# A change to a kernel

A Trainium2 kernel in Tile for eight cores. Each change is traced through the code before it is run; then its result is given, and at the end why.

## The inputs

From the reference program:

~~~python
kernel_name = 'mk_perceiver_d1_seqx_r8_67f90d'
~~~

The reference program's inputs, by name, type and shape, before any split over the cores:

~~~text
x: bfloat16 [128, 32, 128]
ctx_1024: bfloat16 [128, 257, 128]
fside_SxS2_0: bfloat16 [32, 257]
L0_attn_Wq: bfloat16 [128, 128]
L0_attn_bq: bfloat16 [128]
L0_attn_Wk: bfloat16 [128, 128]
L0_attn_bk: bfloat16 [128]
L0_attn_Wv: bfloat16 [128, 128]
L0_attn_bv: bfloat16 [128]
L0_attn_Wo: bfloat16 [128, 128]
L0_attn_bo: bfloat16 [128]
L0_ffn_gate_w: bfloat16 [128, 8]
L0_ffn_w1: bfloat16 [8, 128, 256]
L0_ffn_b1: bfloat16 [8, 256]
L0_ffn_w2: bfloat16 [8, 256, 128]
L0_ffn_b2: bfloat16 [8, 128]
L0_ffn_ln_g: bfloat16 [8, 128]
L0_ffn_ln_b: bfloat16 [8, 128]
~~~

## The kernel

This version passes the check below. Lines that stand in the diff are not repeated here, as marked.

~~~python
# ... lines 1 to 3 stand in the diff
import concourse.tile as tile
from concourse import mybir
BF = mybir.dt.bfloat16
F32 = mybir.dt.float32
AF = mybir.ActivationFunctionType
ALU = mybir.AluOpType
AX = mybir.AxisListType
NB = 16
L = 32
S = 257
D = 128
H = 16
E = 8
NTB = 4
SCALE = 1.0 / float(np.sqrt(8.0))
def input_shard_spec():
    sh = ("core_a", "core_b", "hbm")
    return {"x": (sh, None, None), "ctx_1024": (sh, None, None)}
def _consts():
    p = np.arange(128)
    cols = {}
    cols["I"] = np.eye(128)
    blk8 = ((p[:, None] % 64) // 8 == np.arange(8)[None, :]).astype(np.float32)
    cols["blk8x"] = np.repeat(blk8[:, :, None], 32, axis=2).reshape(128, 256)
    blk4 = ((p[:, None] % 32) // 8 == np.arange(4)[None, :]).astype(np.float32)
    cols["blk4x"] = np.repeat(blk4[:, :, None], 32, axis=2).reshape(128, 128)
    cols["R4"] = (p[:, None] == 32 * np.arange(4)[None, :]).astype(np.float32)
    cols["ones"] = np.ones((128, 128))
    n_first = sum(v.shape[1] for v in cols.values())
    rep = np.zeros((128, 4, 4, 32))
    for b in range(4):
        for r in range(4):
            rep[32 * b + np.arange(32), b, r, np.arange(32)] = 1
    cols["Irep"] = rep.reshape(128, 512)
    n = np.arange(32)[None, :]
    m = (p % 32)[:, None]
    delta = (n - m).astype(np.float64)
    cols["decay"] = np.where(delta < 0, 0.0, np.maximum(delta, 1.0) ** -0.25)
    cols["maskV"] = (p[:, None] // 32 == (np.arange(32) // 8)[None, :]).astype(np.float32)
    cols["hsel"] = np.tile((p[:, None] // 32 == np.arange(4)[None, :]).astype(np.float32), (1, 16))
    cols["C"] = np.eye(128) - 1.0 / 128
    off, o = {}, 0
    arrs = []
    for k, v in cols.items():
        off[k] = (o, v.shape[1])
        o += v.shape[1]
# ... lines 50 to 69 stand in the diff
    cdram = nc.inline_tensor(carr, name="consts")
    xflat = x[:, :, :].flatten_outer_dims()
    oflat = out[:, :, :].flatten_outer_dims()
    with tc.sbuf_pool(name="const", bufs=1) as cp, tc.sbuf_pool(name="work", bufs=3) as wp, \
            tc.sbuf_pool(name="big", bufs=4) as bp, tc.psum_pool(name="ps", bufs=1) as pp:
        K = cp.tile([128, carr.shape[1]], BF, name="K")
        def k(name, lo=0, hi=None, n=128):
            o, w = coff[name]
            return K[0:n, o + lo:o + (w if hi is None else hi)]
        xs = cp.tile([128, NTB, D], BF, name="xs")
        V = cp.tile([128, NB, 2, D], BF, name="V")
        Vt = cp.tile([16, D], BF, name="Vt")
        Vz = cp.tile([128, NB, D], BF, name="Vz")
        fst = cp.tile([32, S], BF, name="fst")
        Wq = cp.tile([128, D], BF, name="Wq")
        Wk = cp.tile([128, D], BF, name="Wk")
        Wv = cp.tile([128, D], BF, name="Wv")
        Wo = cp.tile([128, D], BF, name="Wo")
        brow = cp.tile([128, 4, D], BF, name="brow")
        gw = cp.tile([128, E], BF, name="gw")
        w1 = cp.tile([128, E, 2 * D], BF, name="w1")
        b1 = cp.tile([128, E, 2 * D], BF, name="b1")
        w2 = cp.tile([128, E, 2, D], BF, name="w2")
        b2 = cp.tile([1, E, D], BF, name="b2")
        b2z = cp.tile([128, E, D], BF, name="b2z")
# ... lines 95 to 106 stand in the diff
                out=V[:, b0:b1_, :, :],
# ... lines 108 to 132 stand in the diff
        If32 = cp.tile([128, 128], F32, name="If32")
        gwf = cp.tile([128, E], F32, name="gwf")
        x1 = cp.tile([128, NTB, D], F32, name="x1")
        x2 = cp.tile([128, NTB, D], F32, name="x2")
        xtT = cp.tile([128, NTB, D], BF, name="xtT")
        wE = cp.tile([128, NTB, E], F32, name="wE")
        wET = cp.tile([128, NTB, D], BF, name="wET")
        mT = cp.tile([128, 2, L], BF, name="mT")
        m256 = cp.tile([128, L], BF, name="m256")
        KT = cp.tile([128, NB, 2, 128], BF, name="KT")
        KTt = cp.tile([128, 16], BF, name="KTt")
        qT = cp.tile([128, NTB, 128], BF, name="qT")
        Qb = cp.tile([128, NB, 8, L], BF, name="Qb")
        w2c = cp.tile([128, E, 2, D], BF, name="w2c")
        VbX = cp.tile([128, NTB, 4, 4, 36], BF, name="VbX")
        osb = cp.tile([128, NTB, D], BF, name="osb")
        every = cp.tile([128, 8, NTB, D], BF, name="every")
        def psb(name, shape, dt_, tag):
            return pp.tile(shape, dt_, name=name, tag=tag, bufs={"s": 3, "nd": 3, "b": 2}[tag])
        def ln_stats(src, tag):
            st = wp.tile([128, 6], F32, name="st" + tag, tag="st" + tag)
            mv = wp.tile([128, 2], F32, name="mv" + tag, tag="mv" + tag)
            rs = wp.tile([128, 1], F32, name="rs" + tag, tag="rs" + tag)
            ev.bn_stats(st[:], src)
            ev.bn_aggr(mv[:], st[:])
            eg.tensor_scalar(rs[:], mv[:, 1:2], 1e-5, None, ALU.add)
            eg.tensor_tensor(rs[:], rs[:], pw[:, 0:1], ALU.pow)
            return mv, rs
        def layernorm(src, dst, tag):
            mv, rs = ln_stats(src, tag)
# ... lines 163 to 171 stand in the diff
            mv = wp.tile([128, 4, 2], F32, name="mvq%d" % ts[0], bufs=1)
            rs = wp.tile([128, 4], F32, name="rsq%d" % ts[0], bufs=1)
            for i, t in enumerate(ts):
                st = wp.tile([128, 6], F32, name="stq")
                ev.bn_stats(st[:], xs[:, t, :])
                ev.bn_aggr(mv[:, i, :], st[:])
            eg.tensor_scalar(rs[:, 0:n], mv[:, 0:n, 1], 1e-5, None, ALU.add)
            eg.tensor_tensor(rs[:, 0:n], rs[:, 0:n], pw[:, 0:n], ALU.pow)
            return [(t, mv[:, i, 0:1], rs[:, i:i + 1]) for i, t in enumerate(ts)]
        def q_build(t, mean, rstd, eng):
            xq = wp.tile([128, D], BF, name="xq")
            ev.tensor_scalar(xq[:], xs[:, t, :], mean, rstd, ALU.subtract, ALU.mult)
            pq = psb("pq", [128, 128], BF, "b")
            et.transpose(pq[:], xq[:], I)
            ev.tensor_copy(qT[:, t, :], pq[:])
            for jj in range(2):
                eng.tensor_tensor(
                    Qb[:, 4 * t + 2 * jj:4 * t + 2 * jj + 2, :, :],
                    qT[:, t, 64 * jj:64 * jj + 64].rearrange("p (b l) -> p b l", b=2).unsqueeze(2).to_broadcast([128, 2, 8, L]),
# ... lines 191 to 216 stand in the diff
                pst = psb("pst", [128, 512], F32, "s")
# ... lines 218 to 281 stand in the diff
            for h4 in range(4):
                et.matmul(po[:, 128 + h4:144:4], lhsT=dn[:, h4, :, :].rearrange("p b l -> p (b l)"), rhs=k("R4"), start=True, stop=True)
            for h4 in range(4):
                et.matmul(po[:, 0:128], lhsT=nm[:, h4, :, :].rearrange("p b l -> p (b l)"), rhs=I, start=(h4 == 0), stop=(h4 == 3))
            rd = wp.tile([128, H], F32, name="rd")
            ev.reciprocal(rd[:], po[:, 128:144])
            o1 = wp.tile([128, H, 8], F32, name="o1")
# ... lines 289 to 310 stand in the diff
                et.matmul(pqk[:, i, :], lhsT=brow[:, i, :], rhs=ones, start=False, stop=True)
# ... lines 312 to 322 stand in the diff
                et.matmul(pv[:, j, :], lhsT=ones, rhs=brow[:, 2, :], start=False, stop=True)
# ... lines 324 to 330 stand in the diff
            for g2 in range(2):
                for j in range(4):
                    for r in range(2):
# ... lines 334 to 345 stand in the diff
                    et.matmul(pnd[32 * j:32 * j + 32, g, :], lhsT=ED[:, g, j, :], rhs=VbX[:, t, j, g, :], start=True, stop=True, tile_position=(0, 32 * j))
            rdb = wp.tile([128, 4, 4], F32, name="rdb")
            ev.reciprocal(rdb[:], pnd[:, :, 32:36])
            o2 = wp.tile([128, 4, 4, 8], BF, name="o2")
# ... lines 350 to 373 stand in the diff
            ev.tensor_copy(sc[:], pg[:])
            mx = wp.tile([128, 8], F32, name="mx")
            ev.max(mx[:], sc[:])
            dl = wp.tile([128, 1], F32, name="dl")
            ev.tensor_tensor(dl[:], mx[:, 0:1], mx[:, 1:2], ALU.subtract)
            th = wp.tile([128, 1], F32, name="th")
            ea.activation(th[:], dl[:], AF.Tanh, scale=0.5)
            a_ = wp.tile([128, 1], F32, name="a_")
            ev.tensor_scalar(a_[:], th[:], -0.5, 0.5, ALU.mult, ALU.add)
            m1 = wp.tile([128, E], F32, name="m1")
            ev.tensor_scalar(m1[:], sc[:], mx[:, 0:1], th[:], ALU.is_ge, ALU.mult)
            m2 = wp.tile([128, E], F32, name="m2")
# ... lines 386 to 395 stand in the diff
                ph = psb("ph", [128, 2, 2, 128], F32, "s")
                for ee in range(2):
                    e = 2 * e2 + ee
                    for c in range(2):
# ... lines 400 to 407 stand in the diff
                pz = psb("pz", [128, 4, D], F32, "nd")
                et.matmul(pz[:], lhsT=xtT[:, t, :], rhs=k("C").unsqueeze(1).to_broadcast([128, 4, 128]), start=True, stop=False)
                et.matmul(pz[:], lhsT=ones, rhs=b2z[:, es, :], start=False, stop=False)
                for e4 in range(4):
                    e = 4 * hf + e4
                    for c in range(2):
                        et.matmul(pz[:, e4, :], lhsT=hT[:, e, c, :], rhs=w2c[:, e, c, :], start=False, stop=(e4 == 3 and c == 1))
                sq = wp.tile([128, 4, D], BF, name="sq")
# ... lines 416 to 454 stand in the diff
                inc = cc.remote_dma_broadcast_einops(every[:, :, t0:t1], osb[:, t0:t1, :], remote_sem=recv, repeat="R p t d -> S p R t d")
# ... lines 456 to 503 stand in the diff
~~~

## The check

Each version is built for the chip and then run in the instruction-level simulator with its race detector on. The run must end, and the outputs must be finite and agree with the reference within bounds. A version can fail by a data race, a semaphore race, a deadlock, NaN or inf, wrong values, a read of memory that it has not written, or a refusal by the build. The simulator fills memory that was never written with NaN and refuses most reads of bytes that still belong to an earlier tile. Tile gives a tile its slot at its first write; tiles of one tag take their slots in the order in which the code first writes them, while other ready work may be reordered; a deadlock over slots is found when the kernel is built.

## Change 1, to the kernel above

~~~diff
--- before.py
+++ after.py
@@ -1,3 +1,4 @@
+import heapq
 import numpy as np
 import ml_dtypes
 import concourse.bass as bass
@@ -50,20 +51,16 @@
         arrs.append(v.astype(np.float32))
     return np.concatenate(arrs, axis=1).astype(ml_dtypes.bfloat16), off, n_first
 class Pin:
-    def __init__(self, tc, eng, name, on):
-        self.tc, self.eng, self.name, self.on = tc, eng, name, on
+    def __init__(self, tc, eng):
+        self.tc, self.eng = tc, eng
     def __getattr__(self, attr):
         f = getattr(self.eng, attr)
         def g(*a, **k):
-            r = f(*a, **k)
-            if self.name in self.on:
-                self.tc.keep_in_program_order(r)
-            return r
+            return self.tc.keep_in_program_order(f(*a, **k))
         return g
 def kernel(tc, ins, outs):
     nc = tc.nc
-    on = set()
-    ev, ea, eg, et = (Pin(tc, getattr(nc, n), n, on) for n in ("vector", "scalar", "gpsimd", "tensor"))
+    ev, ea, eg, et, es_ = (Pin(tc, getattr(nc, n)) for n in ("vector", "scalar", "gpsimd", "tensor", "sync"))
     x, ctx, fs = ins["x"], ins["ctx_1024"], ins["fside_SxS2_0"]
     out = outs[0]
     carr, coff, nfirst = _consts()
@@ -95,12 +92,11 @@
         lng = cp.tile([128, E, D], BF, name="lng")
         lnb = cp.tile([128, D], BF, name="lnb")
         wEb = cp.tile([128, NTB, 128], BF, name="wEb")
-        on.update(("vector", "gpsimd"))
         ev.memset(Vz[:], 0.0)
         pw = cp.tile([128, E], F32, name="pw")
         eg.memset(pw[:], -0.5)
         xr = xflat.rearrange("(t p) d -> p t d", p=128)
-        nc.sync.dma_start(out=xs[:, 0], in_=xr[:, 0])
+        es_.dma_start(out=xs[:, 0], in_=xr[:, 0])
         ea.dma_start(out=K[:, 0:nfirst], in_=cdram[:, 0:nfirst])
         def load_ctx(eng, b0, b1_):
             eng.dma_start(
@@ -108,25 +104,25 @@
                 in_=ctx[b0:b1_, 0:256, :].rearrange("b (p c) d -> p b c d", c=2),
             )
         load_ctx(ea, 0, 2)
-        load_ctx(nc.sync, 2, 4)
-        nc.sync.dma_start(out=fst[:], in_=fs[:, :])
-        nc.sync.dma_start(out=Vt[:], in_=ctx[:, 256, :])
-        nc.sync.dma_start(out=xs[:, 1:], in_=xr[:, 1:])
-        load_ctx(nc.sync, 4, 8)
-        load_ctx(nc.sync, 8, 12)
+        load_ctx(es_, 2, 4)
+        es_.dma_start(out=fst[:], in_=fs[:, :])
+        es_.dma_start(out=Vt[:], in_=ctx[:, 256, :])
+        es_.dma_start(out=xs[:, 1:], in_=xr[:, 1:])
+        load_ctx(es_, 4, 8)
+        load_ctx(es_, 8, 12)
         for j in range(4):
-            nc.sync.dma_start(out=Vz[32 * j:32 * j + 1, j:NB:4, :], in_=ctx[j:NB:4, 256, :].unsqueeze(0))
-        load_ctx(nc.sync, 12, 16)
-        nc.sync.dma_start(out=K[:, nfirst:], in_=cdram[:, nfirst:])
-        nc.sync.dma_start(out=Wq[:], in_=ins["L0_attn_Wq"][:, :])
-        nc.sync.dma_start(out=Wk[:], in_=ins["L0_attn_Wk"][:, :])
-        nc.sync.dma_start(out=Wv[:], in_=ins["L0_attn_Wv"][:, :])
-        nc.sync.dma_start(out=Wo[:], in_=ins["L0_attn_Wo"][:, :])
-        nc.sync.dma_start(out=gw[:], in_=ins["L0_ffn_gate_w"][:, :])
-        nc.sync.dma_start(out=w2[:], in_=ins["L0_ffn_w2"][:, :, :].rearrange("e (p c) d -> p e c d", c=2))
-        nc.sync.dma_start(out=b2[:], in_=ins["L0_ffn_b2"][:, :].unsqueeze(0))
-        nc.sync.dma_start(out=w1[:], in_=ins["L0_ffn_w1"][:, :, :].rearrange("e d f -> d e f"))
-        nc.sync.dma_start(out=lng[:], in_=ins["L0_ffn_ln_g"][:, :].partition_broadcast(128))
+            es_.dma_start(out=Vz[32 * j:32 * j + 1, j:NB:4, :], in_=ctx[j:NB:4, 256, :].unsqueeze(0))
+        load_ctx(es_, 12, 16)
+        es_.dma_start(out=K[:, nfirst:], in_=cdram[:, nfirst:])
+        es_.dma_start(out=Wq[:], in_=ins["L0_attn_Wq"][:, :])
+        es_.dma_start(out=Wk[:], in_=ins["L0_attn_Wk"][:, :])
+        es_.dma_start(out=Wv[:], in_=ins["L0_attn_Wv"][:, :])
+        es_.dma_start(out=Wo[:], in_=ins["L0_attn_Wo"][:, :])
+        es_.dma_start(out=gw[:], in_=ins["L0_ffn_gate_w"][:, :])
+        es_.dma_start(out=w2[:], in_=ins["L0_ffn_w2"][:, :, :].rearrange("e (p c) d -> p e c d", c=2))
+        es_.dma_start(out=b2[:], in_=ins["L0_ffn_b2"][:, :].unsqueeze(0))
+        es_.dma_start(out=w1[:], in_=ins["L0_ffn_w1"][:, :, :].rearrange("e d f -> d e f"))
+        es_.dma_start(out=lng[:], in_=ins["L0_ffn_ln_g"][:, :].partition_broadcast(128))
         I = k("I")
         ones = k("ones")
         scr = nc.dram_tensor("scr", [NTB, H, 128, 8], F32)
@@ -163,9 +159,9 @@
             ev.tensor_scalar(dst, src, mv[:, 0:1], rs[:], ALU.subtract, ALU.mult)
         def late_loads():
             for i, nme in enumerate(("bq", "bk", "bv", "bo")):
-                nc.sync.dma_start(out=brow[0:1, i, :], in_=ins["L0_attn_" + nme][:].unsqueeze(0))
-            nc.sync.dma_start(out=b1[0:1, :, :], in_=ins["L0_ffn_b1"][:, :].unsqueeze(0))
-            nc.sync.dma_start(out=lnb[0:E, :], in_=ins["L0_ffn_ln_b"][:, :])
+                es_.dma_start(out=brow[0:1, i, :], in_=ins["L0_attn_" + nme][:].unsqueeze(0))
+            es_.dma_start(out=b1[0:1, :, :], in_=ins["L0_ffn_b1"][:, :].unsqueeze(0))
+            es_.dma_start(out=lnb[0:E, :], in_=ins["L0_ffn_ln_b"][:, :])
         Ets, EMts = {}, {}
         def q_stats(ts):
             n = len(ts)
@@ -191,26 +187,24 @@
                     k("blk8x").rearrange("p (h l) -> p h l", h=8).unsqueeze(1).to_broadcast([128, 2, 8, L]),
                     ALU.mult,
                 )
-        def gen_pre(t):
-            pk = psb("pk", [128, 4, 2, 128], BF, "nd")
-            for j in range(4):
+        def pre_k(t, j2):
+            pk = psb("pk", [128, 2, 2, 128], BF, "nd")
+            for jj in range(2):
                 for c in range(2):
-                    et.transpose(pk[:, j, c, :], V[:, 4 * t + j, c, :], I)
-                if j % 2 == 1:
-                    (ea.copy if (j == 1 and t <= 1) else ev.tensor_copy)(
-                        KT[:, 4 * t + j - 1:4 * t + j + 1, :, :], pk[:, j - 1:j + 1, :, :])
-            if t == 0:
-                pm = psb("pm", [128, 3, L], BF, "b")
-                for c in range(2):
-                    et.transpose(pm[:, c, :], fst[:, c:256:2], k("I", 0, 32, 32))
-                ev.tensor_copy(mT[:], pm[:, 0:2, :])
-                pm2 = psb("pm2", [128, L], F32, "b")
-                et.matmul(pm2[:], lhsT=fst[:, 256:257].to_broadcast([32, 128]), rhs=k("I", 0, 32, 32), start=True, stop=True)
-                ev.tensor_copy(m256[:], pm2[:])
-                pkt = psb("pkt", [128, 16], BF, "b")
-                et.transpose(pkt[:], Vt[:], k("I", 0, 16, 16))
-                ev.tensor_copy(KTt[:], pkt[:])
-            yield
+                    et.transpose(pk[:, jj, c, :], V[:, 4 * t + 2 * j2 + jj, c, :], I)
+            (ea.copy if j2 == 0 else ev.tensor_copy)(KT[:, 4 * t + 2 * j2:4 * t + 2 * j2 + 2, :, :], pk[:])
+        def masks():
+            pm = psb("pm", [128, 2, L], BF, "b")
+            for c in range(2):
+                et.transpose(pm[:, c, :], fst[:, c:256:2], k("I", 0, 32, 32))
+            ev.tensor_copy(mT[:], pm[:])
+            pm2 = psb("pm2", [128, L], F32, "b")
+            et.matmul(pm2[:], lhsT=fst[:, 256:257].to_broadcast([32, 128]), rhs=k("I", 0, 32, 32), start=True, stop=True)
+            ev.tensor_copy(m256[:], pm2[:])
+            pkt = psb("pkt", [128, 16], BF, "b")
+            et.transpose(pkt[:], Vt[:], k("I", 0, 16, 16))
+            ev.tensor_copy(KTt[:], pkt[:])
+        def tail(t):
             Et = wp.tile([128, 2, 256], BF, name="Et")
             for r in range(2):
                 rr = slice(64 * r, 64 * r + 64)
@@ -218,64 +212,84 @@
                 for j in range(4):
                     b = 4 * t + j
                     et.matmul(pst[32 * j:32 * j + 32, 0:256], lhsT=KTt[rr, b:b + 1].to_broadcast([64, 32]), rhs=Qb[rr, b, :, :],
-                                     start=True, stop=True, tile_position=(64 * r, 32 * j))
+                              start=True, stop=True, tile_position=(64 * r, 32 * j))
                 ea.activation(Et[:, r, :], pst[:, 0:256], AF.Exp, scale=SCALE)
             EMt = wp.tile([128, 2, 256], BF, name="EMt")
             eg.tensor_tensor(
                 EMt[:].rearrange("p r (h l) -> p (r h) l", h=8), Et[:].rearrange("p r (h l) -> p (r h) l", h=8),
                 m256[:].unsqueeze(1).to_broadcast([128, H, L]), ALU.mult)
             Ets[t], EMts[t] = Et, EMt
-            yield
-        nmdn = {}
-        def gen_pair(t, j2):
-            nd = psb("nd", [128, 2, 2, 128], F32, "nd")
+        nmdn, nds, ExMs = {}, {}, {}
+        def scores(b):
+            Ex = bp.tile([128, 2, 2, 256], BF, name="Ex")
+            EM = bp.tile([128, 2, 2, 256], BF, name="EM")
+            pss = [psb("ps%d" % r, [128, 2, 256], F32, "s") for r in range(2)]
+            for c in range(2):
+                for r in range(2):
+                    rr = slice(64 * r, 64 * r + 64)
+                    et.matmul(pss[r][:, c, :], lhsT=KT[rr, b, c, :], rhs=Qb[rr, b, :, :], start=True, stop=True)
+            for r in range(2):
+                ea.activation(Ex[:, r], pss[r][:], AF.Exp, scale=SCALE)
+                (eg if (b % 4 == 1 and r == 1) else ev).tensor_tensor(
+                    EM[:, r].rearrange("p c (h l) -> p c h l", h=8),
+                    Ex[:, r].rearrange("p c (h l) -> p c h l", h=8),
+                    mT[:].unsqueeze(2).to_broadcast([128, 2, 8, L]), ALU.mult)
+            ExMs[b] = (Ex, EM)
+        def av(b):
+            t, j = b // 4, b % 4
+            jj = j % 2
+            if jj == 0:
+                nds[b // 2] = psb("nd", [128, 2, 2, 128], F32, "nd")
+            nd = nds[b // 2]
+            Ex, EM = ExMs.pop(b)
+            Et, EMt = Ets[t], EMts[t]
+            for q in (1, 0):
+                for s in range(3):
+                    for g in range(4):
+                        r = slice(32 * g, 32 * g + 32)
+                        lh = slice(128 * (g % 2), 128 * (g % 2) + 128)
+                        if s < 2:
+                            rhs = (EM, Ex)[q][:, g // 2, s, lh]
+                            lhsT = V[:, b, s, r] if q == 0 else ones[:, 0:32]
+                        else:
+                            rhs = (EMt, Et)[q][:, g // 2, lh]
+                            lhsT = Vz[:, b, r] if q == 0 else k("R4", j, j + 1).to_broadcast([128, 32])
+                        et.matmul(nd[r, jj, q, :], lhsT=lhsT, rhs=rhs, start=(s == 0), stop=(s == 2), tile_position=(0, 32 * g))
+        def evac(t, j2):
             if j2 == 0:
                 nm = wp.tile([128, 4, 4, L], BF, name="nm")
                 dn = wp.tile([128, 4, 4, L], BF, name="dn")
                 nmdn[t] = (nm, dn)
             nm, dn = nmdn[t]
-            Et, EMt = Ets[t], EMts[t]
-            ExM = []
-            for jj in range(2):
-                b = 4 * t + 2 * j2 + jj
-                Ex = bp.tile([128, 2, 2, 256], BF, name="Ex")
-                EM = bp.tile([128, 2, 2, 256], BF, name="EM")
-                pss = [psb("ps%d" % r, [128, 2, 256], F32, "s") for r in range(2)]
-                for c in range(2):
-                    for r in range(2):
-                        rr = slice(64 * r, 64 * r + 64)
-                        et.matmul(pss[r][:, c, :], lhsT=KT[rr, b, c, :], rhs=Qb[rr, b, :, :], start=True, stop=True)
-                for r in range(2):
-                    ea.activation(Ex[:, r], pss[r][:], AF.Exp, scale=SCALE)
-                    ev.tensor_tensor(
-                        EM[:, r].rearrange("p c (h l) -> p c h l", h=8),
-                        Ex[:, r].rearrange("p c (h l) -> p c h l", h=8),
-                        mT[:].unsqueeze(2).to_broadcast([128, 2, 8, L]), ALU.mult)
-                ExM.append((b, Ex, EM))
-            yield
-            for jj, (b, Ex, EM) in enumerate(ExM):
-                j = 2 * j2 + jj
-                for q in range(2):
-                    for s in range(3):
-                        for g in range(4):
-                            r = slice(32 * g, 32 * g + 32)
-                            lh = slice(128 * (g % 2), 128 * (g % 2) + 128)
-                            if s < 2:
-                                rhs = (EM, Ex)[q][:, g // 2, s, lh]
-                                lhsT = V[:, b, s, r] if q == 0 else ones[:, 0:32]
-                            else:
-                                rhs = (EMt, Et)[q][:, g // 2, lh]
-                                lhsT = Vz[:, b, r] if q == 0 else k("R4", j, j + 1).to_broadcast([128, 32])
-                            et.matmul(nd[r, jj, q, :], lhsT=lhsT, rhs=rhs, start=(s == 0), stop=(s == 2), tile_position=(0, 32 * g))
+            nd = nds.pop(2 * t + j2)
             blk = k("blk4x").rearrange("p (h l) -> p h l", h=4)
+            ea.copy(
+                dn[:, :, 2 * j2:2 * j2 + 2, :].rearrange("p h b l -> p b h l"),
+                nd[:, :, 1, :].rearrange("p j (h l) -> p j h l", h=4))
             ev.tensor_tensor(
                 nm[:, :, 2 * j2:2 * j2 + 2, :].rearrange("p h b l -> p b h l"),
                 nd[:, :, 0, :].rearrange("p j (h l) -> p j h l", h=4),
                 blk.unsqueeze(1).to_broadcast([128, 2, 4, L]), ALU.mult)
-            ea.copy(
-                dn[:, :, 2 * j2:2 * j2 + 2, :].rearrange("p h b l -> p b h l"),
-                nd[:, :, 1, :].rearrange("p j (h l) -> p j h l", h=4))
-            yield
+        def gen_A():
+            for b in range(NB + 1):
+                t, j = b // 4, b % 4
+                if b < NB:
+                    scores(b)
+                    if j == 0:
+                        tail(t)
+                if b > 0:
+                    av(b - 1)
+                    if j % 2 == 0:
+                        evac((b - 1) // 4, ((b - 1) % 4) // 2)
+                if t + 1 < NTB:
+                    if j == 0:
+                        q_build(*qst[t + 1], eg)
+                    elif j >= 2:
+                        pre_k(t + 1, j - 2)
+                if j == 1 and t > 0:
+                    spawn(0.0, gen_post(t - 1))
+                yield 1.35
+            spawn(0.0, gen_post(NTB - 1))
         def gen_post(t):
             nm, dn = nmdn[t]
             po = psb("po", [128, 144], F32, "nd")
@@ -289,22 +303,25 @@
             ev.tensor_tensor(
                 o1[:], po[:, 0:128].rearrange("p (h e) -> p h e", h=H),
                 rd[:].unsqueeze(2).to_broadcast([128, H, 8]), ALU.mult)
+            yield 1.0
             osc = wp.tile([128, D], F32, name="osc")
-            nc.sync.dma_start(out=scr[t].rearrange("h p e -> p h e"), in_=o1[:])
+            es_.dma_start(out=scr[t].rearrange("h p e -> p h e"), in_=o1[:])
             for y0 in range(2):
-                nc.sync.dma_start(
+                es_.dma_start(
                     out=osc[y0:128:2, :],
                     in_=scr[t].rearrange("h (j y l) e -> y j h (l e)", j=4, y=2)[y0])
-            yield
+            yield 5.6
             eg.tensor_tensor(x1[:, t, :], osc[:], xs[:, t, :], ALU.add)
+            spawn(0.4, gen_B(t))
         def gen_B(t):
             xn = wp.tile([128, D], BF, name="xn")
             layernorm(x1[:, t, :], xn[:], "b")
+            yield 2.2
             pT = psb("pT", [128, 512], F32, "b")
             et.matmul(pT[:], lhsT=xn[:], rhs=k("Irep"), start=True, stop=True)
             xnT = wp.tile([128, 4, 4, L], BF, name="xnT")
             ea.copy(xnT[:].rearrange("p b r l -> p (b r l)"), pT[:])
-            yield
+            yield 1.1
             pqk = psb("pqk", [128, 2, 128], F32, "b")
             for i, w in ((1, Wk), (0, Wq)):
                 et.matmul(pqk[:, i, :], lhsT=w[:], rhs=xnT[:, :, 0, :], start=True, stop=False)
@@ -312,11 +329,12 @@
             qk = wp.tile([128, 2, 128], BF, name="qk")
             ev.tensor_copy(qk[:], pqk[:])
             Kb = wp.tile([128, 4, 8, L], BF, name="Kb")
-            ev.tensor_tensor(
-                Kb[:],
-                qk[:, 1, :].rearrange("p (b l) -> p b l", b=4).unsqueeze(2).to_broadcast([128, 4, 8, L]),
-                k("blk8x").rearrange("p (h l) -> p h l", h=8).unsqueeze(1).to_broadcast([128, 4, 8, L]),
-                ALU.mult)
+            for jh in range(2):
+                (ev if jh == 0 or t == NTB - 1 else eg).tensor_tensor(
+                    Kb[:, 2 * jh:2 * jh + 2],
+                    qk[:, 1, 64 * jh:64 * jh + 64].rearrange("p (b l) -> p b l", b=2).unsqueeze(2).to_broadcast([128, 2, 8, L]),
+                    k("blk8x").rearrange("p (h l) -> p h l", h=8).unsqueeze(1).to_broadcast([128, 2, 8, L]),
+                    ALU.mult)
             pv = psb("pv", [128, 4, 128], F32, "b")
             for j in range(4):
                 et.matmul(pv[:, j, :], lhsT=xnT[:, j, :, :].rearrange("p r l -> p (r l)"), rhs=Wv[:], start=True, stop=False)
@@ -324,7 +342,7 @@
             ev.tensor_tensor(
                 VbX[:, t].rearrange("p j g c -> p (j g) c")[:, :, 0:32], pv[:].rearrange("p j (g c) -> p (j g) c", g=4),
                 k("maskV").unsqueeze(1).to_broadcast([128, 16, 32]), ALU.mult)
-            yield
+            yield 2.3
             ED = wp.tile([128, 4, 4, L], BF, name="ED")
             Eb = wp.tile([128, 2, 256], BF, name="Eb")
             psq = [psb("pS%d" % r, [128, 512], F32, "s") for r in range(2)]
@@ -334,12 +352,14 @@
                         rr = slice(64 * r, 64 * r + 64)
                         o_ = 128 * g2 + 32 * j
                         et.matmul(psq[r][:, o_:o_ + 32], lhsT=Kb[rr, j, 4 * g2:4 * g2 + 4, :].rearrange("p h l -> p (h l)"), rhs=qk[rr, 0, 32 * j:32 * j + 32], start=True, stop=True)
+            if t == NTB - 1:
+                exps_done()
             for r in range(2):
                 ea.activation(Eb[:, r, :], psq[r][:, 0:256], AF.Exp, scale=SCALE)
             ev.tensor_tensor(
                 ED[:].rearrange("p g b l -> p (g b) l"), Eb[:].rearrange("p r (x l) -> p (r x) l", l=L),
                 k("decay").unsqueeze(1).to_broadcast([128, 16, L]), ALU.mult)
-            yield
+            yield 1.7
             pnd = psb("pnd", [128, 4, 36], F32, "b")
             for g in range(4):
                 for j in range(4):
@@ -350,24 +370,27 @@
             ev.tensor_tensor(
                 o2[:], pnd[:, :, 0:32].rearrange("p g (k e) -> p g k e", k=4),
                 rdb[:].unsqueeze(3).to_broadcast([128, 4, 4, 8]), ALU.mult)
-            yield
+            yield 1.2
             po2 = psb("po2", [128, 128], BF, "b")
             et.transpose(po2[:], o2[:].rearrange("p g k e -> p (g k e)"), I)
             o2T = wp.tile([128, 128], BF, name="o2T")
             ea.copy(o2T[:], po2[:])
+            yield 0.6
             px = psb("px", [128, 128], F32, "b")
             et.matmul(px[:], lhsT=ones, rhs=brow[:, 3, :], start=True, stop=False)
             et.matmul(px[:], lhsT=o2T[:], rhs=Wo[:], start=False, stop=True)
             ev.tensor_tensor(x2[:, t, :], px[:], x1[:, t, :], ALU.add)
-            yield
+            yield 1.6
             xt = wp.tile([128, D], F32, name="xt")
             layernorm(x2[:, t, :], xt[:], "c")
+            yield 2.0
             pT3 = psb("pT3", [128, 128], F32, "b")
             et.transpose(pT3[:], xt[:], If32[:])
             xtf = wp.tile([128, 128], F32, name="xtf")
             ev.tensor_copy(xtf[:], pT3[:])
             ea.copy(xtT[:, t, :], pT3[:])
-            yield
+            spawn(0.0, gen_C(t), c_gate)
+            yield 0.8
             pg = psb("pg", [128, E], F32, "b")
             et.matmul(pg[:], lhsT=xtf[:], rhs=gwf[:], start=True, stop=True)
             sc = wp.tile([128, E], F32, name="sc")
@@ -386,12 +409,13 @@
             ev.tensor_scalar(m2[:], sc[:], mx[:, 1:2], a_[:], ALU.is_ge, ALU.mult)
             ev.tensor_tensor(wE[:, t, :], m1[:], m2[:], ALU.add)
             ev.tensor_copy(wEb[:, t, 0:E], wE[:, t, :])
+            yield 1.8
             pw8 = psb("pw8", [128, 128], BF, "b")
             et.transpose(pw8[:], wEb[:, t, :], I)
             ev.tensor_copy(wET[:, t, :], pw8[:])
-            yield
+            yield 0
         def gen_C(t):
-            hT = wp.tile([128, E, 2, 128], BF, name="hT", bufs=2)
+            hT = wp.tile([128, E, 2, 128], BF, name="hT", bufs=4)
             for e2 in range(4):
                 ph = psb("ph", [128, 2, 2, 128], F32, "s")
                 for ee in range(2):
@@ -400,8 +424,7 @@
                         et.matmul(ph[:, ee, c, :], lhsT=w1[:, e, c:256:2], rhs=xtT[:, t, :], start=True, stop=False)
                         et.matmul(ph[:, ee, c, :], lhsT=b1[:, e, c:256:2], rhs=ones, start=False, stop=True)
                 ea.activation(hT[:, 2 * e2:2 * e2 + 2], ph[:], AF.Gelu)
-                if e2 % 2 == 1:
-                    yield
+                yield 0.6
             zg = wp.tile([128, E, D], BF, name="zg")
             for hf in range(2):
                 es = slice(4 * hf, 4 * hf + 4)
@@ -416,39 +439,44 @@
                 ea.activation(sq[:], pz[:], AF.Square)
                 ss = wp.tile([128, 4], F32, name="ss")
                 ev.tensor_reduce(ss[:], sq[:], AX.X, ALU.add)
+                yield 1.6
                 rz = wp.tile([128, 4], F32, name="rz")
                 eg.tensor_scalar(rz[:], ss[:], 1.0 / D, 1e-6, ALU.mult, ALU.add)
                 eg.tensor_tensor(rz[:], rz[:], pw[:, 0:4], ALU.pow)
                 eg.tensor_tensor(rz[:], rz[:], wE[:, t, es], ALU.mult)
+                yield 1.7
                 zc = wp.tile([128, 4, D], BF, name="zc")
                 ev.tensor_tensor(zc[:], pz[:], rz[:].unsqueeze(2).to_broadcast([128, 4, D]), ALU.mult)
                 ev.tensor_tensor(zg[:, es, :], zc[:], lng[:, es, :], ALU.mult)
-                yield
+                yield 0.3
+            yield 1.2
             pf = psb("pf", [128, D], F32, "b")
             et.matmul(pf[:], lhsT=wET[:, t, :], rhs=lnb[:], start=True, stop=False)
             for e in range(E):
                 et.matmul(pf[:], lhsT=I, rhs=zg[:, e, :], start=False, stop=(e == E - 1))
             ev.tensor_tensor(osb[:, t, :], pf[:], x2[:, t, :], ALU.add)
-            yield
+            c_done(t)
+            yield 0
         def weights_prep():
             eg.tensor_copy(gwf[:], gw[:])
             eg.tensor_copy(If32[:], I)
             eg.tensor_copy(VbX[:].rearrange("p t j g c -> p (t j g) c")[:, :, 32:36],
-                                  k("hsel", 0, 4).unsqueeze(1).to_broadcast([128, NTB * 16, 4]))
-            yield
+                           k("hsel", 0, 4).unsqueeze(1).to_broadcast([128, NTB * 16, 4]))
+            yield 6.0
             w2s = wp.tile([128, 16], F32, name="w2s", bufs=1)
-            ev.tensor_reduce(w2s[:], w2[:].rearrange("p e c d -> p (e c) d"), AX.X, ALU.add)
-            eg.tensor_scalar(w2s[:], w2s[:], 1.0 / D, None, ALU.mult)
             for e in range(E):
+                ev.tensor_reduce(w2s[:, 2 * e:2 * e + 2], w2[:, e], AX.X, ALU.add)
+                eg.tensor_scalar(w2s[:, 2 * e:2 * e + 2], w2s[:, 2 * e:2 * e + 2], 1.0 / D, None, ALU.mult)
                 eg.tensor_tensor(
                     w2c[:, e], w2[:, e], w2s[:, 2 * e:2 * e + 2].unsqueeze(2).to_broadcast([128, 2, D]), ALU.subtract)
-                if e % 2 == 1:
-                    yield
+                yield 1.5
             b2s = wp.tile([1, E], F32, name="b2s", bufs=1)
-            ev.tensor_reduce(b2s[:], b2[:], AX.X, ALU.add)
-            eg.tensor_scalar(b2s[:], b2s[:], 1.0 / D, None, ALU.mult)
-            eg.tensor_tensor(b2z[0:1], b2[:], b2s[:].unsqueeze(2).to_broadcast([1, E, D]), ALU.subtract)
-            yield
+            for h in range(2):
+                hs = slice(4 * h, 4 * h + 4)
+                ev.tensor_reduce(b2s[:, hs], b2[:, hs], AX.X, ALU.add)
+                eg.tensor_scalar(b2s[:, hs], b2s[:, hs], 1.0 / D, None, ALU.mult)
+                eg.tensor_tensor(b2z[0:1, hs], b2[:, hs], b2s[:, hs].unsqueeze(2).to_broadcast([1, 4, D]), ALU.subtract)
+                yield 1.5
         def send(t0, t1):
             with tc.collective(replica_groups=[list(range(8))], shared_outs=[every[:, :, t0:t1]], sems=1) as cc:
                 (recv,) = cc.sems
@@ -456,48 +484,47 @@
                 cc.wait_inc(recv, inc, acquire=[every[:, :, t0:t1]])
             ofr = oflat.rearrange("(r t p) d -> t p r d", r=8, t=NTB)
             for t in range(t0, t1):
-                (nc.sync if t % 2 else ea).dma_start(out=ofr[t], in_=every[:, :, t])
-        def run(g, n=99):
-            for _ in range(n):
-                if next(g, "end") == "end":
-                    return False
-            return True
-        Bs = [gen_B(t) for t in range(NTB)]
-        Cs = [gen_C(t) for t in range(NTB)]
-        wprep = weights_prep()
+                (es_ if t % 2 else ea).dma_start(out=ofr[t], in_=every[:, :, t])
+        queue, seq, now, gates = [], [0], [0.0], {"exps": None}
+        c_gate = "exps"
+        def spawn(dt, g, gate=None):
+            t0 = now[0] + dt
+            if gate is not None:
+                if gates[gate] is None:
+                    held.append(g)
+                    return
+                t0 = max(t0, gates[gate])
+                gates[gate] = t0 + 3.2
+            seq[0] += 1
+            heapq.heappush(queue, (t0, seq[0], g))
+        held = []
+        def exps_done():
+            gates["exps"] = now[0] + 0.8
+            for g in held:
+                spawn(0.0, g, "exps")
+        done = set()
+        def c_done(t):
+            done.add(t)
+            if done == {0, 1, 2}:
+                send(0, 3)
+            elif len(done) == NTB:
+                send(3, 4)
+        qst = {}
         for q in q_stats([0]):
             q_build(*q, ev)
-        run(gen_pre(0))
+        pre_k(0, 0)
+        pre_k(0, 1)
+        masks()
         for q in q_stats([1, 2, 3]):
-            q_build(*q, ev if q[0] < 2 else eg)
+            qst[q[0]] = q
         for mt in (brow, lnb, b1, b2z, wEb):
             ev.memset(mt[:], 0.0)
         late_loads()
-        on.clear()
-        active = []
-        for t in range(NTB):
-            if t + 1 < NTB:
-                run(gen_pre(t + 1))
-            for j2 in range(2):
-                g = gen_pair(t, j2)
-                while run(g, 1):
-                    for a in active:
-                        run(a, 1)
-                if t > 0:
-                    on.update(("vector", "gpsimd"))
-                    run(wprep, 1)
-                    on.clear()
-            run(gen_post(t))
-            active.append(Bs[t])
-        on.update(("vector", "gpsimd"))
-        run(wprep)
-        on.clear()
-        for i in range(40):
-            for t in range(NTB):
-                run(Bs[t], 1)
-        for i in range(40):
-            for t in range(NTB):
-                if i >= 2 * t:
-                    run(Cs[t], 1)
-        send(0, 3)
-        send(3, 4)
+        now[0] = 5.0
+        spawn(0.0, gen_A())
+        spawn(12.0, weights_prep())
+        while queue:
+            now[0], _, g = heapq.heappop(queue)
+            dt = next(g, None)
+            if dt is not None:
+                spawn(dt, g)
~~~

### Trace

1. Hunks in order.
 - `heapq` import. `Pin` loses `name, on`, and every call goes through `keep_in_program_order`; tensor, scalar and the new `es_` (sync) are now pinned.
 - Loads move from `nc.sync` to `es_`, in the same order.
 - `gen_pre` splits into `pre_k` (tag nd, pk [128,2,2,128]), `masks` (tag b) and `tail` (tag s).
 - `gen_pair` splits into `scores`, `av` and `evac`, driven by `gen_A`.
 - Yields carry delays. `Kb` is written in halves. `hT` goes to bufs=4. `w2s`/`b2s` are written in slices.
 - A heap of generators replaces the fixed loops, with gate `exps` for `gen_C`. `send` is called from `c_done`.

2. Names. Are `on`, `run` or `nmdn` left dangling? All printed uses of `on` and `run` are removed. `nmdn, nds, ExMs`, `held`, `done`, `qst` and `c_gate` are bound before the `while queue` loop runs the generators that use them. `es_` differs from the local slice `es`. Heap tuples hold a unique `seq`, so generators are never compared. A finished generator gives None; `yield 0` gives 0, which is not None, so it is pushed again.

3. `gen_A`, first trips. b=0: `scores(0)`, `tail(0)`, then `q_build(1)`. b=1: `scores(1)`, `av(0)` allocates nd. b=2: `scores(2)`, `av(1)`, `evac(0,0)`, `pre_k(1,0)`. b=3: `av(2)` allocates nd, `pre_k(1,1)`. b=4: `scores(4)` needs KT[4..7] (written at b=2,3) and Qb[4..7] (written at b=0); `tail(1)`, `av(3)`, `evac(0,1)`. b=5: `gen_post(0)` is spawned after both halves of nm and dn. Last, b=16: `av(15)`, `evac(3,1)`, then post(3). Batch 0 has q_build, `pre_k(0,0)`, `pre_k(0,1)` and `masks` before the loop. Each read follows its write in the code.

4. Fully pinned engines raise a deadlock question: does any first write need a slot whose last reader comes later in the code? If none does, code order itself satisfies every wait.
 - Tag s (3): `pss` takes two, both read by Exp in the same call. `pst`, `psq` and `ph` are read before the next yield. No more than two are open.
 - Tag b (2): pq, pm, pm2, pkt, pT, pqk, pv, pnd, po2, px, pT3, pg, pw8 and pf each have their printed readers in the step that writes them.
 - Tag nd (3) in `gen_A`: nd opens at odd b and closes at the next even b. In between at most one pk or po is allocated, and those close in their own step.

5. Tag nd in `gen_C` is tighter, since pz stays open over `yield 1.6` and `yield 1.7`. Times: `gen_A` step b is at 5+1.35b; b=16 is 26.6, post(3) 27.95, B(3) 34.95, its scores 40.55. The gate becomes 41.35. C0 starts at 41.35 and C1 at 44.55. B(2) reaches its spawn at 42.25 and gets 47.75. C3 gets 50.95. Relative to C0, pz opens and closes at: C0 2.4–5.7 and 6.0–9.3; C1 5.6–8.9 and 9.2–12.5; C2 8.8–12.1 and 12.4–15.7; C3 12.0–15.3 and 15.6–18.9. At 8.8 C0b, C1a and C2a are open: three. At 9.2 C1a has closed. At 12.0 C1b, C2a and C3a: three. At 12.4 C2a has closed. Never four, and in rotation too each evicted tile is already closed. All po and nd use ended before 41.35.

6. Work tiles (3 slots) open across yields. B instances are 5.4 apart; xn lives 2.2, qk and Kb 2.3, ED 1.7, xt 2.0, osc 5.6: at most two open. zg lives 5.7 to 10.8 within C, with C spaced 3.2: two open. ss and rz live under 2. The four hT tiles have four slots. The single mvq1/rsq1 pair serves q_build up to b=8 and is not reallocated.

7. Are prepared weights written before they are read? `weights_prep` starts at 17: gwf, If32 and VbX columns 32:36. B(0) starts at 18.75 and reads VbX later. From 23, eight steps of 1.5 finish w2c by 35; the b2z halves come at 35 and 36.5. The first pz is at 43.75. Each w2s pair is written by `tensor_reduce(w2s[:, 2 * e:2 * e + 2], ...)` just before use. wE[3] is written at 48.45 and wET[3] at 50.25; C3's rz reads at 54.95. For C0 to C2 the gap is wider.

8. PSUM accumulation in `av`. nd is 2·2·128·4 = 2048 bytes, one bank. The Trainium skill's PSUM page says a `first_mm` clears bits over the bank in the quadrants written. In quadrant g the order is s=0,1,2 for q=1, then s=0,1,2 for q=0, so one group is open at a time; closed groups keep their data because bits, not data, are cleared. `tile_position=(0, 32 * g)` uses only row position 0. `scores` keeps r=0 and r=1 in different tiles, so two row tiles do not share a bank.

9. Operands on new engines. GPSIMD now takes EM for b%4==1, r=1 (Ex, mT, EM in SBUF) and, for t < NTB - 1, half of Kb (qk, K in SBUF). The PSUM rule against GpSimd is not touched. `evac` has scalar and vector both read nd, and Tile orders same-bank pairs of two engines. pk is copied by `ea.copy`, and a bf16 read of PSUM is allowed. Kb shapes: [128,2,8,32] on all three operands.

10. Space: hT adds 2·4096 = 8 KiB. Listed const tiles come to about 85 KiB, big 16 KiB, work roughly 60 KiB; far below 208 KiB.

11. Sends. pf comes at 52.15, 55.35, 58.55 and 61.75, so `done == {0, 1, 2}` holds at C2 and `send(0, 3)` precedes `send(3, 4)`, on every core alike. C3's rz ties near 58.55 with the first send. If the wait sits on that engine, it depends only on peers' tiles 0..2, already produced earlier in code order. The remaining C3 work is delayed, not blocked in a circle. Each send has its own `sems=1` and its own slice of `every`. scr is written and then read in the same code order as before, on the same queue. The middle lines of the collective are left out.

12. `keep_in_program_order` on a DMA or a matmul is new in the printed lines; nothing printed refuses it, and the returned value is not used in them.

13. Forecast: no fault followed to failure. The riskiest access is the fourth pz opening (C2a) on three nd banks under pinned engines, closed by `gates[gate] = t0 + 3.2`. The version should pass.

Verdict before the run: it passes the check (chance of passing: 83 in 100).

### Result

The version passed the check.

## Why change 1 passed

A near version deadlocked:

~~~text
concourse.bass_interp.DeadlockException: Deadlock detected!
Tile hT_1499 (needed by I-1509, InstActivation from kernel.py::59) is waiting for a slot of tag 'hT' (without tag= or offset=, a tile's tag is its name) of pool 'work' (bufs=2); all of that tag's slots are held by hT_1452, hT_1463.
Tile ph_1551 (needed by I-1552, InstMatmult from kernel.py::59) is waiting for a slot of tag 's' of pool 'ps' (bufs=3); all of that tag's slots are held by ph_1500, ph_1531, ph_1541.
If the tiles on a line above must be live at the same time, raise bufs= for their tag or give some of them another tag.
[cut]
~~~

From that version to this one:

~~~diff
--- before.py
+++ after.py
@@ -416,5 +416,5 @@
             yield 0
         def gen_C(t):
-            hT = wp.tile([128, E, 2, 128], BF, name="hT", bufs=2)
+            hT = wp.tile([128, E, 2, 128], BF, name="hT", bufs=4)
             for e2 in range(4):
                 ph = psb("ph", [128, 2, 2, 128], F32, "s")
@@ -495,4 +495,5 @@
                     return
                 t0 = max(t0, gates[gate])
+                gates[gate] = t0 + 3.2
             seq[0] += 1
             heapq.heappush(queue, (t0, seq[0], g))
~~~

The risk is in `gen_C`. Every engine call is now pinned to code order, so a first write whose slot is freed only by later code can close a circle.

In the near version nothing advances the gate. C0 and C1 both start at 41.35 and C2 at 42.25. C0 and C1 hold both `hT` slots until their second `pz` matmuls at 47.35. C2's first Gelu, I-1509, needs a third, `hT_1499`. ScalarE is pinned behind it, so the three held `ph` tiles are not drained. `ph_1551` then stops TensorE before the matmuls that would free an `hT`. The message names these tiles; which C owns each is likely.

Here `gates[gate] = t0 + 3.2` starts the Cs at 41.35, 44.55, 47.75 and 50.95. C2's Gelu at 47.75 follows C0's last `hT` read at 47.35, and C3's at 50.95 follows C1's at 50.55. So spacing alone fits two slots by code order (not run), and `bufs=4` removes the wait outright.

With `bufs=4` but no spacing, C3's first `pz` at 50.05 would be a fourth open on three nd slots (not run). The deciding rule, slots per tag under pinned order, comes from the code and the message.

On a chip. No chip run of this version is shown, and a pass in the simulator leaves that open.

The trace in hindsight. Step 5 decided it, with step 6's "The four hT tiles have four slots". Its start times and open and close times recompute correctly, never more than three `pz` open.

Step 10 is false in two figures: const tiles "about 85 KiB" sum to 81,082 bytes (about 79 KiB), and work "roughly 60 KiB" exceeds 65 KiB (67,072 bytes before the small tiles). The total stays well below 208 KiB.

Step 11's "If the wait sits on that engine" was a guess; by default `cc.wait_inc` executes nothing and holds no engine. Step 11's "The middle lines of the collective are left out" is false: the kernel prints line 455, `inc = cc.remote_dma_broadcast_einops(...)`, and the diff prints lines 454 and 456 on either side of it, so the whole collective can be read. Step 12's doubt about pinning a DMA or a matmul is settled by the build.

To carry over. When a change pins engines to program order and interleaves generators by a clock, list for each tag the open and close times of every instance, and check that each first write beyond `bufs` comes after the last reader of the slot it reuses.
